# Rescheduling of a two-layer graph kernel: adjacency lead, magnitude and split order, tensor-engine start-up, and the last store

A Trainium2 kernel in raw Bass, reviewed for correctness before it was run.

## The reference

~~~python
import numpy as np
import jax
import jax.numpy as jnp
def _softmax(x, axis=-1):
    return jax.nn.softmax(x, axis=axis)
def _gelu(x):
    return jax.nn.gelu(x, approximate=True)
def _silu(x):
    return jax.nn.silu(x)
def _sigmoid(x):
    return jax.nn.sigmoid(x)
def _layernorm(x, axis=-1, eps=1e-05):
    m = jnp.mean(x, axis=axis, keepdims=True)
    v = jnp.var(x, axis=axis, keepdims=True)
    return (x - m) / jnp.sqrt(v + eps)
def _scatter_add(tgt, idx, src, axis=0):
    return tgt.at[idx].add(src)
def _segment_sum(src, seg, n):
    return jax.ops.segment_sum(src, seg, n)
kernel_name = 'mk_adj_resnorm_d2_adj_r2_579776'
def setup_inputs(seed: int=0):
    np.random.seed(seed)
    _w = jnp.asarray
    def _rec_inputs():
        import jax
        import jax.numpy as jnp
        _gk = jax.random.key(seed)
        x = 7.22e-05 + 1 * jax.random.normal(jax.random.fold_in(_gk, 1), (8, 1024, 256), jnp.float32)
        _w = (1.0 + jnp.arange(1024, dtype=jnp.float32)) ** (-0.5)
        _w = _w / _w.mean()
        _pij = jnp.clip(0.0078125 * _w[:, None] * _w[None, :], 0.0, 1.0)
        _a = jax.random.uniform(jax.random.fold_in(_gk, 2), (8, 1024, 1024)) < _pij
        _a = jnp.logical_or(_a, jnp.swapaxes(_a, -1, -2))
        _a = jnp.logical_or(_a, jnp.eye(1024, dtype=bool))
        _af = _a.astype(jnp.float32)
        _af = _af * jax.random.uniform(jax.random.fold_in(_gk, 3), (8, 1024, 1024), jnp.float32, 0.05, 1)
        adj = _af
        return (x, adj)
    x, adj = _rec_inputs()
    def _L0_gnn_setup():
        import jax, jax.numpy as jnp
        import numpy as np
        key = jax.random.key(seed)
        k1, k2, k3 = jax.random.split(key, 3)
        B, N, F, D = (8, 1024, 256, 256)
        x = jax.random.normal(k1, (B, N, F), dtype=jnp.float32)
        a = jax.random.uniform(k2, (B, N, N), dtype=jnp.float32)
        kernel = jax.random.normal(k3, (F, D), dtype=jnp.float32) * (1.0 / np.sqrt(F))
        return {'x': x, 'a': a, 'kernel': kernel}
    _L0_gnn_all = _L0_gnn_setup()
    _L0_gnn_in = {k: v for k, v in _L0_gnn_all.items() if k in ('kernel',)}
    del _L0_gnn_all
    def _L1_gnn_setup():
        import jax, jax.numpy as jnp
        import numpy as np
        EPS = 1e-06
        key = jax.random.key(seed)
        k1, k2, k3 = jax.random.split(key, 3)
        B, N, F, O = (8, 2048, 256, 256)
        x = jax.random.normal(k1, (B, N, F), dtype=jnp.float32)
        adj = jax.random.uniform(k2, (B, N, N), dtype=jnp.float32)
        W = jax.random.normal(k3, (O, 2 * F), dtype=jnp.float32) * (1.0 / np.sqrt(2 * F))
        return {'x': x, 'adj': adj, 'W': W}
    _L1_gnn_all = _L1_gnn_setup()
    _L1_gnn_in = {k: v for k, v in _L1_gnn_all.items() if k in ('W',)}
    del _L1_gnn_all
    return {'x': x, 'adj': adj, 'L0_gnn_kernel': _L0_gnn_in['kernel'], 'L1_gnn_W': _L1_gnn_in['W']}
def reference(x, adj, L0_gnn_kernel, L1_gnn_W):
    import jax
    import jax.numpy as jnp
    def _L0_gnn_ref(x, a, kernel):
        import jax, jax.numpy as jnp
        import numpy as np
        t = jnp.einsum('bnm,bmf->bnf', a, x)
        out = jnp.einsum('bnf,fd->bnd', t, kernel)
        out = jax.nn.relu(out)
        mask = (jnp.sum((x != 0).astype(jnp.float32), axis=-1, keepdims=True) > 0).astype(jnp.float32)
        return out * mask
    def _L1_gnn_ref(x, adj, W):
        import jax, jax.numpy as jnp
        import numpy as np
        EPS = 1e-06
        deg = jnp.sum(adj, axis=-1, keepdims=True)
        agg = jnp.einsum('bij,bjf->bif', adj, x) / jnp.maximum(deg, EPS)
        cat = jnp.concatenate([x, agg], axis=2)
        out = jnp.einsum('bnf,of->bno', cat, W)
        return jax.nn.relu(out)
    x = _layernorm(x + _L0_gnn_ref(x, adj, L0_gnn_kernel), axis=-1)
    x = _layernorm(x + _L1_gnn_ref(x, adj, L1_gnn_W), axis=-1)
    return x
_drawn_inputs = setup_inputs
def setup_inputs(seed=0):
    import zlib
    import numpy as np
    out = dict(_drawn_inputs(seed))
    spreads = {}
    factors = {}
    for name, (base, spread) in spreads.items():
        noise = np.random.default_rng([zlib.crc32(name.encode()), seed]).standard_normal(out[name].shape)
        drawn = base * np.exp(spread * noise) if base else spread * noise
        out[name] = jnp.asarray(drawn.astype(out[name].dtype))
    for name, factor in factors.items():
        out[name] = (out[name] * factor).astype(out[name].dtype)
    return out
~~~

## The kernel before

This version passed the check below.

~~~python
import concourse.bass as bass
from concourse import mybir
from contextlib import ExitStack
P = 128
def graph_layers(nc: bass.Bass, adjt: bass.AP, x: bass.AP, xt: bass.AP, k0: bass.AP, w1: bass.AP, out: bass.AP):
    fp32, fp16, bf16, u32 = mybir.dt.float32, mybir.dt.float16, mybir.dt.bfloat16, mybir.dt.uint32
    ALU = mybir.AluOpType
    ACT = mybir.ActivationFunctionType
    AX = mybir.AxisListType
    B, T = adjt.shape[0], adjt.shape[1]
    F = x.shape[3]
    FT = F // P
    N = T * P
    LN_EPS = 1e-5
    DEG_EPS = 1e-6
    TOP = 2.0 ** 14
    LEAST = 2.0 ** -59
    EXPONENT = 0x7F800000
    Y_DOWN = 2.0 ** -23
    X1_UP = 2.0 ** 11
    Z_DOWN = 2.0 ** -19
    HALF = T // 2
    AHEAD = 4
    ROWS = [(0,), (1, 2), (3, 4), (5, 6), (7,)] + [()] * 3
    MAGS_EARLY = [(0,), (1,), (2,), (), (), (), (), ()]
    MAGS_LATE = [(), (), (3,), (4,), (5,), (6,), (7,), ()]
    Y_AFTER = [(), (0,), (1,), (2,), (3,), (4, 5), (6, 7), ()]
    SPLITS = {1: 0, 2: 1, 3: 2, 4: 3}
    FIRST_SUMS = (0, 2, 3, 5)
    FIRST_MAXIMA = (1, 4, 6, 7)
    BEFORE = 5
    FIRST_ROWS = HALF
    LATE = range(1, 4)
    ctx = ExitStack()
    with ctx:
        def sb(name, shape, dt=fp32):
            return ctx.enter_context(nc.sbuf_tensor(name, shape, dt))
        def ps(name, dt=fp32):
            return [ctx.enter_context(nc.psum_tensor(f"{name}{i}", [P, 512], dt)) for i in range(2)]
        def sem(name):
            return ctx.enter_context(nc.semaphore(name))
        adj_in = sb("adj_in", [P, T, T * P])
        adj_h, adj_l = sb("adj_h", [P, T, T * P], fp16), sb("adj_l", [P, T, T * P], fp16)
        x_in = sb("x_in", [P, T, F])
        xt_in = sb("xt_in", [P, FT, N])
        xt_h, xt_l = sb("xt_h", [P, FT, N], fp16), sb("xt_l", [P, FT, N], fp16)
        k_in, w_in = sb("k_in", [P, FT, F]), sb("w_in", [P, FT, 2 * F])
        k_h, k_l = sb("k_h", [P, FT, F], fp16), sb("k_l", [P, FT, F], fp16)
        w_h, w_l = sb("w_h", [P, FT, 2 * F], fp16), sb("w_l", [P, FT, 2 * F], fp16)
        ident = sb("ident", [P, P], fp16)
        y_h, y_l = sb("y_h", [P, T, F], fp16), sb("y_l", [P, T, F], fp16)
        z_h, z_l = sb("z_h", [P, T, F + 2], fp16), sb("z_l", [P, T, F], fp16)
        rel = sb("rel", [P, 2, F])
        pre0 = sb("pre0", [P, T, F])
        x1 = sb("x1", [P, T, F])
        x1_h, x1_l = sb("x1_h", [P, T, F], fp16), sb("x1_l", [P, T, F], fp16)
        x1t = sb("x1t", [P, 2, 2, FT, P], fp16)
        u = sb("u", [P, T, F])
        v = sb("v", [P, 2, F])
        pre1 = sb("pre1", [P, 2, F])
        res = sb("res", [P, T, F])
        stats = sb("stats", [P, 2, T, 6])
        moments = sb("moments", [P, 2, T, 2])
        std = sb("std", [P, 2, T])
        rstd = sb("rstd", [P, 2, T])
        eps0, eps1 = sb("eps0", [P, 1]), sb("eps1", [P, 1])
        root_first = sb("root_first", [P, 1])
        deg = sb("deg", [P, T])
        rdeg = sb("rdeg", [P, T])
        OF_X, OF_A, OF_W, OF_K = 0, 1, T + 1, T + 2
        mag, top, power, rec, scale, inv = (sb(n, [P, T + 3]) for n in ("mag", "top", "power", "rec", "scale", "inv"))
        def of(tile, first, count=1):
            return tile[:, first:first + count]
        x_s, k_s, w_s = of(scale, OF_X), of(scale, OF_K), of(scale, OF_W)
        deg_least = sb("deg_least", [P, T])
        abs_out = sb("abs_out", [P, 2, T * P], bf16)
        abs_quarter = sb("abs_quarter", [P, N // 2], bf16)
        abs_row = sb("abs_row", [P, 2, F], bf16)
        abs_out_w = sb("abs_out_w", [P, FT, 2 * F], bf16)
        deg_q, deg_qe = sb("deg_q", [P, 1]), sb("deg_qe", [P, 1])
        row_mag, mask, unmask = sb("row_mag", [P, T]), sb("mask", [P, T]), sb("unmask", [P, T])
        xt_mag, xk_inv = sb("xt_mag", [P, 2 * FT]), sb("xk_inv", [P, 1])
        agg_inv = sb("agg_inv", [P, T])
        agg_ps, uz_ps, y_ps = ps("agg_ps"), ps("uz_ps"), ps("y_ps")
        def x_half(tile, half):
            return tile[:, :, half * N // 2:(half + 1) * N // 2]
        def is_first(b):
            return isinstance(b, int) and b == 0
        def y_banks(b):
            return y_ps + uz_ps
        tr_ps = [ctx.enter_context(nc.psum_tensor(f"tr_ps{i}", [P, 1024], fp16)) for i in range(2)]
        adj_loaded = [sem(f"adj_loaded{i}") for i in range(T)]
        x_loaded, xt_loaded, k_loaded, w_loaded = (sem(f"{n}_loaded") for n in ("x", "xt", "k", "w"))
        xt0_loaded = [sem(f"xt0_loaded{k}") for k in range(FT)]
        stored = [sem(f"stored{i}") for i in range(2)]
        ident_zero, consts = sem("ident_zero"), sem("consts")
        top_ready = sem("top_ready")
        stats_seen, mag_seen = sem("stats_seen"), sem("mag_seen")
        pre0_ready, x1l_ready = sem("pre0_ready"), sem("x1l_ready")
        y_done, agg0_done, agg1_done, tr_done, uz_done = (sem(f"{n}_done") for n in ("y", "agg0", "agg1", "tr", "uz"))
        adj_mag_ready, adjh_ready, xth_ready, kwh_ready = (sem(f"{n}_ready") for n in ("adj_mag", "adjh", "xth", "kwh"))
        yh_ready, zh_ready, u_ready, rel_ready = (sem(f"{n}_ready") for n in ("yh", "zh", "u", "rel"))
        xt_quarter_ready, row_sum_ready = sem("xt_quarter_ready"), sem("row_sum_ready")
        w_mag_ready = sem("w_mag_ready")
        x1h_ready, x1t_ready = sem("x1h_ready"), sem("x1t_ready")
        std_ready = [sem(f"std{n}_ready") for n in range(2)]
        k_mag_ready, x_mag_ready, row_mag_ready = sem("k_mag_ready"), sem("x_mag_ready"), sem("row_mag_ready")
        xt_mag_ready, first_mag_ready = sem("xt_mag_ready"), sem("first_mag_ready")
        scale_step, scale_ready = sem("scale_step"), sem("scale_ready")
        mask_ready, agg_inv_ready, deg_least_ready = sem("mask_ready"), sem("agg_inv_ready"), sem("deg_least_ready")
        kwl_ready, xtl_ready, adjl_ready, yl_ready, zl_ready = (sem(f"{n}_ready") for n in ("kwl", "xtl", "adjl", "yl", "zl"))
        stats_ready = [sem(f"stats{n}_ready") for n in range(2)]
        moments_ready = [sem(f"moments{n}_ready") for n in range(2)]
        rstd_ready = [sem(f"rstd{n}_ready") for n in range(2)]
        x1_ready, deg_ready, rdeg_ready, agg1_free = sem("x1_ready"), sem("deg_ready"), sem("rdeg_ready"), sem("agg1_free")
        xk_inv_ready, unmask_ready, deg_q_ready = sem("xk_inv_ready"), sem("unmask_ready"), sem("deg_q_ready")
        pre1_ready, out_ready = sem("pre1_ready"), sem("out_ready")
        block = ctx.enter_context(nc.Block())
        @block.sync
        def _(sp):
            for h in range(2):
                sp.sem_inc(stored[h], 16)
            sp.dma_start(k_in[:], k0).then_inc(k_loaded, 16)
            for k in range(FT):
                sp.dma_start(xt_in[:, k], xt[0, :, k]).then_inc(xt0_loaded[k], 16)
            for i in range(T):
                sp.dma_start(adj_in[:, i], adjt[0, i]).then_inc(adj_loaded[i], 16)
            sp.dma_start(x_in[:], x[0]).then_inc(x_loaded, 16)
            sp.dma_start(w_in[:], w1).then_inc(w_loaded, 16)
            def load_adj(b, i):
                sp.wait_ge(adjl_ready, (b - 1) * T + i + 1)
                sp.dma_start(adj_in[:, i], adjt[b, i]).then_inc(adj_loaded[i], 16)
            def store_last(b):
                sp.wait_ge(out_ready, (b + 1) * T)
                sp.dma_start(out[b, :, HALF:T], res[:, HALF:T]).then_inc(stored[1], 16)
            def body(b, more):
                sp.wait_ge(xtl_ready, (b + 1) * 2)
                sp.dma_start(xt_in[:], xt[b + 1]).then_inc(xt_loaded, 16)
                for i in range(AHEAD, T):
                    load_adj(b + 1, i)
                sp.wait_ge(pre0_ready, (b + 1) * T)
                sp.dma_start(x_in[:], x[b + 1]).then_inc(x_loaded, 16)
                if more:
                    for i in range(AHEAD):
                        load_adj(b + 2, i)
                store_last(b)
            for i in range(AHEAD):
                load_adj(1, i)
            with sp.Fori(0, B - 2) as b:
                body(b, True)
            body(B - 2, False)
            store_last(B - 1)
            for h in range(2):
                sp.wait_ge(stored[h], 16 * (B + 1))
        @block.gpsimd
        def _(pool):
            nc.gpsimd.memset(ident[:], 0.0).then_inc(ident_zero, 1)
            nc.gpsimd.memset(z_h[:, :, F:F + 2], 1.0).then_inc(consts, 1)
            nc.gpsimd.memset(eps0[:], LN_EPS / X1_UP ** 2).then_inc(consts, 1)
            nc.gpsimd.memset(eps1[:], LN_EPS * X1_UP ** 2).then_inc(consts, 1)
            pool.wait_ge(ident_zero, 1)
            nc.gpsimd.affine_select(out=ident[:], in_=ident[:], compare_op=ALU.not_equal, fill=1.0, base=0,
                                    pattern=[[-1, P]], channel_multiplier=1).then_inc(consts, 1)
            def largest(first, count=1):
                pool.sem_inc(mag_seen, 1)
                nc.gpsimd.partition_all_reduce(of(top, first, count), of(mag, first, count), P,
                                               bass.bass_isa.ReduceOp.max).then_inc(top_ready, 1)
            def largest_data(b):
                pool.wait_ge(adj_mag_ready, (b - 1) * T + len(FIRST_SUMS) + T)
                pool.wait_ge(x_mag_ready, b + 1)
                largest(OF_X, 1 + T)
            def split_x1(b, i):
                pool.wait_ge(x1h_ready, b * T + i + 1)
                nc.gpsimd.tensor_tensor(x1_l[:, i], x1[:, i], x1_h[:, i], ALU.subtract).then_inc(x1l_ready, 1)
            def body(b, more):
                for i in range(T):
                    if more and i == T - 1:
                        largest_data(b + 1)
                    pool.wait_ge(rel_ready, b * T + i + 1)
                    nc.gpsimd.tensor_tensor(pre0[:, i], rel[:, i % 2], x_in[:, i], ALU.add).then_inc(pre0_ready, 1)
                    if i in LATE:
                        split_x1(b, i - 1)
                    if i + 1 not in LATE:
                        split_x1(b, i)
            pool.wait_ge(k_mag_ready, 1)
            largest(OF_K)
            pool.wait_ge(x_mag_ready, 1)
            largest(OF_X)
            pool.wait_ge(adj_mag_ready, sum(i < HALF for i in FIRST_SUMS))
            pool.wait_ge(first_mag_ready, sum(i < HALF for i in FIRST_MAXIMA))
            largest(OF_A, HALF)
            pool.wait_ge(adj_mag_ready, len(FIRST_SUMS))
            pool.wait_ge(first_mag_ready, len(FIRST_MAXIMA))
            largest(OF_A + HALF, HALF)
            pool.wait_ge(w_mag_ready, 1)
            largest(OF_W)
            with pool.Fori(0, B - 1) as b:
                body(b, True)
            body(B - 1, False)
        @block.tensor
        def _(pe):
            def project_y(b, i):
                banks = y_banks(b)
                if not (is_first(b) and i < len(banks)):
                    pe.wait_ge(yl_ready, b * T + i + 1 - len(banks))
                if i % HALF == 0:
                    pe.wait_ge(xtl_ready, 2 * b + i // HALF + 1)
                passes = [(xt_h, k_h), (xt_h, k_l), (xt_l, k_h)]
                for k in range(FT):
                    for n, (a, r) in enumerate(passes):
                        last = nc.tensor.matmul(banks[i % len(banks)][:, 0:F], a[:, k, i * P:(i + 1) * P], r[:, k],
                                                start=(k == 0 and n == 0), stop=(k == FT - 1 and n == 2))
                last.then_inc(y_done, 1)
            def aggregate(i, high, low, wide, done, ks=range(T), parts_ready=None, count=0):
                for k in ks:
                    if parts_ready is not None:
                        pe.wait_ge(parts_ready, count + k + 1)
                    at = slice(k * P, (k + 1) * P)
                    nc.tensor.matmul(agg_ps[i % 2][:, 0:wide], adj_h[:, i, at], high[:, k, 0:wide],
                                     start=(k == 0), stop=False)
                    nc.tensor.matmul(agg_ps[i % 2][:, 0:F], adj_h[:, i, at], low[:, k, 0:F], start=False, stop=False)
                    last = nc.tensor.matmul(agg_ps[i % 2][:, 0:wide], adj_l[:, i, at], high[:, k, 0:wide],
                                            start=False, stop=(k == T - 1))
                if k == T - 1:
                    last.then_inc(done, 1)
            def transpose_x1(b, i):
                pe.wait_ge(x1l_ready, b * T + i + 1)
                for n, part in enumerate((x1_h, x1_l)):
                    for k in range(FT):
                        c = (n * FT + k) * P
                        last = nc.tensor.transpose(tr_ps[i % 2][:, c:c + P], part[:, i, k * P:(k + 1) * P], ident[:])
                last.then_inc(tr_done, 1)
            def project_uz(b, i):
                pe.wait_ge(x1t_ready, b * T + i + 1)
                if i == 0:
                    pe.wait_ge(kwl_ready, 2)
                if i >= 2:
                    pe.wait_ge(zl_ready, b * T + i - 1)
                passes = [(0, w_h), (0, w_l), (1, w_h)]
                for k in range(FT):
                    for n, (part, r) in enumerate(passes):
                        last = nc.tensor.matmul(uz_ps[i % 2][:], x1t[:, i % 2, part, k], r[:, k],
                                                start=(k == 0 and n == 0), stop=(k == FT - 1 and n == 2))
                last.then_inc(uz_done, 1)
            def layer0(b, i):
                pe.wait_ge(adjl_ready, b * T + i + 1)
                if i < 2:
                    pe.wait_ge(agg1_free, b * T + i + 1)
                else:
                    pe.wait_ge(rel_ready, b * T + i - 1)
                if i == 0:
                    aggregate(i, y_h, y_l, F, agg0_done, parts_ready=yl_ready, count=b * T)
                else:
                    aggregate(i, y_h, y_l, F, agg0_done)
            def part_of_layer1(b, i, first, end):
                aggregate(i, z_h, z_l, F + 1, agg1_done, range(first, end), parts_ready=zl_ready, count=b * T)
            def layer1(b, i):
                pe.wait_ge(agg1_free, b * T + i + 1)
                aggregate(i, z_h, z_l, F + 1, agg1_done)
            def body(b, more):
                for i in range(T):
                    layer0(b, i)
                    if i >= 2:
                        transpose_x1(b, i - 2)
                    if i >= 3:
                        project_uz(b, i - 3)
                transpose_x1(b, T - 2)
                pe.wait_ge(rel_ready, b * T + T - 1)
                part_of_layer1(b, 0, 0, 4)
                project_uz(b, T - 3)
                pe.wait_ge(rel_ready, b * T + T)
                part_of_layer1(b, 1, 0, 4)
                transpose_x1(b, T - 1)
                project_uz(b, T - 2)
                part_of_layer1(b, 0, 4, 5)
                part_of_layer1(b, 1, 4, 5)
                project_uz(b, T - 1)
                part_of_layer1(b, 0, 5, 7)
                part_of_layer1(b, 1, 5, 7)
                part_of_layer1(b, 0, 7, 8)
                part_of_layer1(b, 1, 7, 8)
                for i in range(1, T):
                    if i >= 2:
                        layer1(b, i)
                    if more:
                        for t in Y_AFTER[i]:
                            project_y(b + 1, t)
            pe.sem_inc(agg1_free, 2)
            pe.wait_ge(kwl_ready, 1)
            for i in range(T):
                project_y(0, i)
            pe.wait_ge(consts, 4)
            with pe.Fori(0, B - 1) as b:
                body(b, True)
            body(B - 1, False)
        @block.scalar
        def _(act):
            def magnitude(b, i, n, before):
                act.wait_ge(adj_loaded[i], 16 * (b + 1))
                if not (is_first(b) and n < 2):
                    act.wait_ge(adj_mag_ready, before + n - 1)
                nc.scalar.activation(abs_out[:, n % 2], adj_in[:, i], ACT.Abs, accum_out=of(mag, OF_A + i)).then_inc(adj_mag_ready, 1)
            def magnitude_first(i):
                magnitude(0, i, FIRST_SUMS.index(i), 0)
            def magnitude_next(b, i):
                magnitude(b, i, i, (b - 1) * T + len(FIRST_SUMS))
            def split_adj(b, i, first=False):
                if not first:
                    act.wait_ge(agg1_done, (b - 1) * T + i + 1)
                nc.scalar.activation(adj_h[:, i], adj_in[:, i], ACT.Copy, scale=of(scale, OF_A + i)).then_inc(adjh_ready, 1)
            def split_x(b, half):
                if half == 0 and not is_first(b):
                    act.wait_ge(scale_ready, BEFORE + b)
                    act.wait_ge(y_done, b * T)
                nc.scalar.activation(x_half(xt_h, half), x_half(xt_in, half), ACT.Copy, scale=x_s).then_inc(xth_ready, 1)
            def split_y(b, i):
                act.wait_ge(y_done, b * T + i + 1)
                nc.scalar.activation(y_h[:, i], y_banks(b)[i % len(y_banks(b))][:, 0:F], ACT.Copy, scale=Y_DOWN).then_inc(yh_ready, 1)
            def root(b, layer, i):
                act.wait_ge(moments_ready[layer], b * T + i + 1)
                nc.scalar.activation(std[:, layer, i:i + 1], moments[:, layer, i, 1:2], ACT.Sqrt,
                                     bias=(eps1 if layer else eps0)[:],
                                     scale=1.0 if layer else 1.0 / X1_UP ** 2).then_inc(std_ready[layer], 1)
            def split_x1(b, i):
                act.wait_ge(x1_ready, b * T + i + 1)
                nc.scalar.activation(x1_h[:, i], x1[:, i], ACT.Copy).then_inc(x1h_ready, 1)
            def row_sum(b, i):
                act.wait_ge(x_loaded, 16 * (b + 1))
                before = 0 if is_first(b) else (b - 1) * T + FIRST_ROWS
                if not (is_first(b) and i < 2):
                    act.wait_ge(row_sum_ready, before + i - 1)
                nc.scalar.activation(abs_row[:, i % 2], x_in[:, i], ACT.Abs, accum_out=row_mag[:, i:i + 1]).then_inc(row_sum_ready, 1)
            def take_x1t(b, i):
                act.wait_ge(tr_done, b * T + i + 1)
                nc.scalar.activation(x1t[:, i % 2].rearrange("p a k m -> p (a k m)"), tr_ps[i % 2][:, 0:4 * P],
                                     ACT.Copy).then_inc(x1t_ready, 1)
            def take_uz(b, i):
                act.wait_ge(uz_done, b * T + i + 1)
                nc.scalar.activation(u[:, i], uz_ps[i % 2][:, 0:F], ACT.Copy, scale=of(inv, OF_W)).then_inc(u_ready, 1)
                nc.scalar.activation(z_h[:, i, 0:F], uz_ps[i % 2][:, F:2 * F], ACT.Copy, scale=Z_DOWN).then_inc(zh_ready, 1)
            def store_first(b):
                act.wait_ge(out_ready, b * T + HALF)
                act.dma_start(out[b, :, 0:HALF], res[:, 0:HALF]).then_inc(stored[0], 16)
            def relu(b, i):
                act.wait_ge(agg0_done, b * T + i + 1)
                if i == 0:
                    act.wait_ge(agg_inv_ready, b + 1)
                nc.scalar.activation(rel[:, i % 2], agg_ps[i % 2][:, 0:F], ACT.Relu,
                                     scale=agg_inv[:, i:i + 1]).then_inc(rel_ready, 1)
            def body(b, more):
                for i in range(T):
                    if i:
                        relu(b, i)
                    if i in LATE:
                        split_x1(b, i - 1)
                    if i >= 2:
                        take_x1t(b, i - 2)
                    if i >= 3:
                        take_uz(b, i - 3)
                    if more:
                        for t in MAGS_EARLY[i]:
                            magnitude_next(b + 1, t)
                    root(b, 0, i)
                    if more:
                        for t in MAGS_LATE[i]:
                            magnitude_next(b + 1, t)
                    if i == T - 1:
                        take_x1t(b, T - 2)
                    if i + 1 not in LATE:
                        split_x1(b, i)
                take_uz(b, T - 3)
                if more:
                    split_x(b + 1, 0)
                take_x1t(b, T - 1)
                take_uz(b, T - 2)
                take_uz(b, T - 1)
                if more:
                    split_x(b + 1, 1)
                for i in range(T):
                    if i >= 1:
                        root(b, 1, i - 1)
                    if more:
                        for t in Y_AFTER[i]:
                            split_y(b + 1, t)
                        split_adj(b + 1, i)
                        for t in ROWS[i]:
                            row_sum(b + 1, t)
                    if i == T - 2:
                        store_first(b)
                if more:
                    relu(b + 1, 0)
                root(b, 1, T - 1)
            act.wait_ge(consts, 4)
            nc.scalar.activation(root_first[:], eps0[:], ACT.Sqrt)
            act.wait_ge(scale_ready, 1)
            nc.scalar.activation(k_h[:], k_in[:], ACT.Copy, scale=k_s).then_inc(kwh_ready, 1)
            act.wait_ge(xt0_loaded[FT - 1], 16)
            nc.scalar.activation(abs_quarter[:], xt_in[:, FT - 1, N // 2:N], ACT.Abs,
                                 accum_out=xt_mag[:, 2 * FT - 1:2 * FT]).then_inc(xt_quarter_ready, 1)
            magnitude_first(0)
            act.wait_ge(scale_ready, 2)
            split_x(0, 0)
            split_x(0, 1)
            magnitude_first(2)
            magnitude_first(3)
            split_y(0, 0)
            split_y(0, 1)
            act.wait_ge(scale_ready, 3)
            split_adj(0, 0, first=True)
            split_y(0, 2)
            split_y(0, 3)
            magnitude_first(5)
            split_y(0, 4)
            split_y(0, 5)
            split_adj(0, 1, first=True)
            split_y(0, 6)
            split_y(0, 7)
            split_adj(0, 2, first=True)
            for i in range(FIRST_ROWS):
                row_sum(0, i)
            split_adj(0, 3, first=True)
            act.wait_ge(w_loaded, 16)
            nc.scalar.activation(abs_out_w[:], w_in[:], ACT.Abs, accum_out=of(mag, OF_W)).then_inc(w_mag_ready, 1)
            act.wait_ge(scale_ready, 4)
            split_adj(0, 4, first=True)
            relu(0, 0)
            split_adj(0, 5, first=True)
            split_adj(0, 6, first=True)
            act.wait_ge(scale_ready, 5)
            nc.scalar.activation(w_h[:], w_in[:], ACT.Copy, scale=w_s).then_inc(kwh_ready, 1)
            split_adj(0, 7, first=True)
            with act.Fori(0, B - 1) as b:
                body(b, True)
            body(B - 1, False)
        @block.vector
        def _(dve):
            def link(ins, at):
                ins.then_inc(scale_step, 1)
                dve.wait_ge(scale_step, at)
            def scales(n, first, count=1):
                dve.wait_ge(top_ready, n + 1)
                t, p, r = (of(tile, first, count) for tile in (top, power, rec))
                at = n * STEPS
                link(nc.vector.tensor_scalar(r, t, LEAST, None, ALU.max), at + 1)
                link(nc.vector.tensor_scalar(p.bitcast(u32), r.bitcast(u32), EXPONENT, None, ALU.bitwise_and), at + 2)
                link(nc.vector.reciprocal(r, p), at + 3)
                link(nc.vector.tensor_scalar(of(inv, first, count), p, 1.0 / TOP, None, ALU.mult), at + 4)
                nc.vector.tensor_scalar(of(scale, first, count), r, TOP, None, ALU.mult).then_inc(scale_ready, 1)
            STEPS = 4
            def magnitude_first(i):
                dve.wait_ge(adj_loaded[i], 16)
                nc.vector.tensor_reduce(of(mag, OF_A + i), adj_in[:, i], AX.X, ALU.max,
                                        apply_absolute_value=True).then_inc(first_mag_ready, 1)
            def magnitude_x(b, q):
                if is_first(b):
                    dve.wait_ge(xt0_loaded[q // 2], 16)
                else:
                    dve.wait_ge(xt_loaded, 16 * b)
                nc.vector.tensor_reduce(xt_mag[:, q:q + 1], xt_in[:, q // 2, q % 2 * N // 2:(q % 2 + 1) * N // 2], AX.X, ALU.max,
                                        apply_absolute_value=True).then_inc(xt_mag_ready, 1)
            def join_magnitude_x(b):
                dve.wait_ge(xt_mag_ready, (b + 1) * 2 * FT - 1)
                nc.vector.tensor_reduce(of(mag, OF_X), xt_mag[:], AX.X, ALU.max).then_inc(x_mag_ready, 1)
            def split_x(b, half):
                dve.wait_ge(xth_ready, 2 * b + half + 1)
                nc.vector.scalar_tensor_tensor(x_half(xt_l, half), x_half(xt_in, half), x_s, x_half(xt_h, half),
                                               ALU.mult, ALU.subtract).then_inc(xtl_ready, 1)
            def split_adj(b, i):
                dve.wait_ge(adjh_ready, b * T + i + 1)
                nc.vector.scalar_tensor_tensor(adj_l[:, i], adj_in[:, i], of(scale, OF_A + i), adj_h[:, i],
                                               ALU.mult, ALU.subtract).then_inc(adjl_ready, 1)
            def split_y(b, i):
                dve.wait_ge(yh_ready, b * T + i + 1)
                nc.vector.scalar_tensor_tensor(y_l[:, i], y_banks(b)[i % len(y_banks(b))][:, 0:F], Y_DOWN, y_h[:, i],
                                               ALU.mult, ALU.subtract).then_inc(yl_ready, 1)
            def sums(b, layer, i):
                dve.wait_ge((pre0_ready, pre1_ready)[layer], b * T + i + 1)
                nc.vector.bn_stats(stats[:, layer, i], pre1[:, i % 2] if layer else pre0[:, i]).then_inc(stats_ready[layer], 1)
            def variance(b, layer, i):
                dve.wait_ge(stats_ready[layer], b * T + i + 1)
                dve.sem_inc(stats_seen, 1)
                nc.vector.bn_aggr(moments[:, layer, i], stats[:, layer, i]).then_inc(moments_ready[layer], 1)
            def inverse_root(b, layer, i):
                dve.wait_ge(std_ready[layer], b * T + i + 1)
                nc.vector.reciprocal(rstd[:, layer, i:i + 1], std[:, layer, i:i + 1]).then_inc(rstd_ready[layer], 1)
            def norm(b, layer, i):
                dve.wait_ge(rstd_ready[layer], b * T + i + 1)
                if layer and i % HALF == 0:
                    dve.wait_ge(stored[i // HALF], 16 * (b + 1))
                dst, pre, ready = (res[:, i], pre1[:, i % 2], out_ready) if layer else (x1[:, i], pre0[:, i], x1_ready)
                nc.vector.tensor_scalar(dst, pre, moments[:, layer, i, 0:1], rstd[:, layer, i:i + 1],
                                        ALU.subtract, ALU.mult).then_inc(ready, 1)
            def degree(b, i):
                dve.wait_ge(agg1_done, b * T + i + 1)
                nc.vector.tensor_scalar(deg[:, i:i + 1], agg_ps[i % 2][:, F:F + 1], deg_q[:], deg_least[:, i:i + 1],
                                        ALU.mult, ALU.max).then_inc(deg_ready, 1)
            def inverse_degree(b, i):
                dve.wait_ge(deg_ready, b * T + i + 1)
                nc.vector.reciprocal(rdeg[:, i:i + 1], deg[:, i:i + 1]).then_inc(rdeg_ready, 1)
            def divide(b, i):
                dve.wait_ge(rdeg_ready, b * T + i + 1)
                nc.vector.scalar_tensor_tensor(v[:, i % 2], agg_ps[i % 2][:, 0:F], rdeg[:, i:i + 1], u[:, i],
                                               ALU.mult, ALU.add).then_inc(agg1_free, 1)
            def residual(b, i):
                dve.wait_ge(agg1_free, 2 + b * T + i + 1)
                nc.vector.scalar_tensor_tensor(pre1[:, i % 2], v[:, i % 2], 0.0, x1[:, i],
                                               ALU.max, ALU.add).then_inc(pre1_ready, 1)
            def layer_scales(b):
                dve.wait_ge(row_sum_ready, b * T + FIRST_ROWS)
                if is_first(b):
                    dve.wait_ge(row_mag_ready, 1)
                nc.vector.tensor_scalar(mask[:], row_mag[:], 0.0, None, ALU.is_gt).then_inc(mask_ready, 1)
                nc.vector.tensor_scalar(xk_inv[:], of(inv, OF_X), of(inv, OF_K), 1.0 / Y_DOWN, ALU.mult, ALU.mult).then_inc(xk_inv_ready, 1)
                dve.wait_ge(mask_ready, b + 1)
                nc.vector.tensor_tensor(unmask[:], of(inv, OF_A, T), mask[:], ALU.mult).then_inc(unmask_ready, 1)
                dve.wait_ge(xk_inv_ready, b + 1)
                dve.wait_ge(unmask_ready, b + 1)
                nc.vector.tensor_scalar(agg_inv[:], unmask[:], xk_inv[:], None, ALU.mult).then_inc(agg_inv_ready, 1)
            def split_z(b, i):
                dve.wait_ge(zh_ready, b * T + i + 1)
                nc.vector.scalar_tensor_tensor(z_l[:, i], uz_ps[i % 2][:, F:2 * F], Z_DOWN, z_h[:, i, 0:F],
                                               ALU.mult, ALU.subtract).then_inc(zl_ready, 1)
            def body(b, more):
                for i in range(T):
                    sums(b, 0, i)
                    variance(b, 0, i)
                    if i >= 3:
                        split_z(b, i - 3)
                    inverse_root(b, 0, i)
                    norm(b, 0, i)
                    if i == 0:
                        nc.vector.tensor_scalar(deg_least[:], of(scale, OF_A, T), deg_qe[:], None, ALU.mult).then_inc(deg_least_ready, 1)
                    if i + AHEAD < T:
                        split_adj(b, i + AHEAD)
                    if more and 3 <= i < 3 + 2 * FT:
                        magnitude_x(b + 1, i - 3)
                    if more and i == 2 + 2 * FT:
                        join_magnitude_x(b + 1)
                if more:
                    scales(BEFORE + b, OF_X, 1 + T)
                split_z(b, T - 3)
                if more:
                    split_x(b + 1, 0)
                split_z(b, T - 2)
                split_z(b, T - 1)
                for i in range(T):
                    degree(b, i)
                    if i:
                        variance(b, 1, i - 1)
                    inverse_degree(b, i)
                    if more:
                        for t in Y_AFTER[i - 1] if i else ():
                            split_y(b + 1, t)
                    divide(b, i)
                    if i:
                        inverse_root(b, 1, i - 1)
                    residual(b, i)
                    sums(b, 1, i)
                    if i:
                        norm(b, 1, i - 1)
                    elif more:
                        split_x(b + 1, 1)
                    if more and i == T - 2:
                        layer_scales(b + 1)
                    if more and i in SPLITS:
                        split_adj(b + 1, SPLITS[i])
                variance(b, 1, T - 1)
                inverse_root(b, 1, T - 1)
                norm(b, 1, T - 1)
            dve.wait_ge(k_loaded, 16)
            nc.vector.tensor_reduce(of(mag, OF_K), k_in[:], AX.XY, ALU.max, apply_absolute_value=True).then_inc(k_mag_ready, 1)
            scales(0, OF_K)
            for q in range(2 * FT - 1):
                magnitude_x(0, q)
            dve.wait_ge(xt_quarter_ready, 1)
            join_magnitude_x(0)
            dve.wait_ge(kwh_ready, 1)
            nc.vector.scalar_tensor_tensor(k_l[:], k_in[:], k_s, k_h[:], ALU.mult, ALU.subtract).then_inc(kwl_ready, 1)
            scales(1, OF_X)
            magnitude_first(1)
            split_x(0, 0)
            split_x(0, 1)
            split_y(0, 0)
            scales(2, OF_A, HALF)
            split_y(0, 1)
            magnitude_first(4)
            split_y(0, 2)
            split_adj(0, 0)
            split_y(0, 3)
            magnitude_first(6)
            split_y(0, 4)
            split_y(0, 5)
            magnitude_first(7)
            split_y(0, 6)
            split_y(0, 7)
            split_adj(0, 1)
            scales(3, OF_A + HALF, HALF)
            dve.wait_ge(x_loaded, 16)
            nc.vector.tensor_reduce(row_mag[:, FIRST_ROWS:T], x_in[:, FIRST_ROWS:T], AX.X, ALU.max,
                                    apply_absolute_value=True).then_inc(row_mag_ready, 1)
            layer_scales(0)
            split_adj(0, 2)
            scales(4, OF_W)
            split_adj(0, 3)
            dve.wait_ge(scale_ready, 5)
            nc.vector.tensor_scalar(deg_q[:], w_s, Z_DOWN, None, ALU.mult).then_inc(deg_q_ready, 1)
            nc.vector.tensor_scalar(deg_qe[:], w_s, Z_DOWN * DEG_EPS, None, ALU.mult).then_inc(deg_q_ready, 1)
            dve.wait_ge(kwh_ready, 2)
            nc.vector.scalar_tensor_tensor(w_l[:], w_in[:], w_s, w_h[:], ALU.mult, ALU.subtract).then_inc(kwl_ready, 1)
            dve.wait_ge(deg_q_ready, 2)
            with dve.Fori(0, B - 1) as b:
                body(b, True)
            body(B - 1, False)
def kernel(x, adj, L0_gnn_kernel, L1_gnn_W):
    import numpy as np
    import concourse.bacc as bacc
    from concourse.bass_utils import run_bass_kernel_spmd
    x, adj, k0, w1 = (np.asarray(a) for a in (x, adj, L0_gnn_kernel, L1_gnn_W))
    B, N, F = x.shape
    T, FT = N // P, F // P
    arrays = {
        "adjt": adj.reshape(B, T, P, T, P).transpose(0, 1, 4, 3, 2).reshape(B, T, P, T * P),
        "x": x.reshape(B, T, P, F).transpose(0, 2, 1, 3),
        "xt": x.reshape(B, N, FT, P).transpose(0, 3, 2, 1),
        "k0": k0.reshape(FT, P, F).transpose(1, 0, 2),
        "w1": w1.reshape(F, 2, FT, P).transpose(3, 2, 1, 0).reshape(P, FT, 2 * F),
    }
    arrays = {n: np.ascontiguousarray(a) for n, a in arrays.items()}
    nc = bacc.Bacc("TRN2", target_bir_lowering=False, num_devices=1)
    aps = {n: nc.dram_tensor(n, a.shape, mybir.dt.from_np(a.dtype), kind="ExternalInput").ap() for n, a in arrays.items()}
    out = nc.dram_tensor("out", (B, P, T, F), mybir.dt.float32, kind="ExternalOutput").ap()
    graph_layers(nc, aps["adjt"], aps["x"], aps["xt"], aps["k0"], aps["w1"], out)
    result = run_bass_kernel_spmd(nc, [arrays], core_ids=[0]).results[0]["out"]
    return np.ascontiguousarray(result.transpose(0, 2, 1, 3)).reshape(B, N, F)
~~~

## The change

The version shortens the adjacency lead from four row tiles to three. It spreads the remaining low-half splits and the magnitude passes over other steps of the batch loop, so that the vector and scalar engines stall the tensor engine less. A loop of dummy identity matmuls at the start warms the tensor engine's clock while the first loads arrive. After the layer-0 loop the first part of layer 1 runs ahead of a transpose, the weight scale and split come earlier in the prologue, and the final store is cut in two so that most of it leaves before the last tile is normalised.

~~~diff
--- before.py
+++ after.py
@@ -19,18 +19,19 @@
     Y_DOWN = 2.0 ** -23
     X1_UP = 2.0 ** 11
     Z_DOWN = 2.0 ** -19
     HALF = T // 2
-    AHEAD = 4
+    AHEAD = 3
     ROWS = [(0,), (1, 2), (3, 4), (5, 6), (7,)] + [()] * 3
-    MAGS_EARLY = [(0,), (1,), (2,), (), (), (), (), ()]
-    MAGS_LATE = [(), (), (3,), (4,), (5,), (6,), (7,), ()]
+    MAGS_EARLY = [(), (0,), (1,), (), (), (), (7,), ()]
+    MAGS_LATE = [(), (), (2,), (3,), (4, 5), (6,), (), ()]
     Y_AFTER = [(), (0,), (1,), (2,), (3,), (4, 5), (6, 7), ()]
-    SPLITS = {1: 0, 2: 1, 3: 2, 4: 3}
+    SPLITS = {1: 0, 3: 1, 5: 2}
     FIRST_SUMS = (0, 2, 3, 5)
     FIRST_MAXIMA = (1, 4, 6, 7)
     BEFORE = 5
     FIRST_ROWS = HALF
+    WARM_UP = 128
     LATE = range(1, 4)
     ctx = ExitStack()
     with ctx:
         def sb(name, shape, dt=fp32):
@@ -148,11 +149,13 @@
                 load_adj(1, i)
             with sp.Fori(0, B - 2) as b:
                 body(b, True)
             body(B - 2, False)
-            store_last(B - 1)
-            for h in range(2):
-                sp.wait_ge(stored[h], 16 * (B + 1))
+            for first, end in ((HALF, T - 1), (T - 1, T)):
+                sp.wait_ge(out_ready, (B - 1) * T + end)
+                sp.dma_start(out[B - 1, :, first:end], res[:, first:end]).then_inc(stored[1], 16)
+            sp.wait_ge(stored[0], 16 * (B + 1))
+            sp.wait_ge(stored[1], 16 * (B + 2))
         @block.gpsimd
         def _(pool):
             nc.gpsimd.memset(ident[:], 0.0).then_inc(ident_zero, 1)
             nc.gpsimd.memset(z_h[:, :, F:F + 2], 1.0).then_inc(consts, 1)
@@ -263,11 +266,11 @@
                     if i >= 2:
                         transpose_x1(b, i - 2)
                     if i >= 3:
                         project_uz(b, i - 3)
-                transpose_x1(b, T - 2)
                 pe.wait_ge(rel_ready, b * T + T - 1)
                 part_of_layer1(b, 0, 0, 4)
+                transpose_x1(b, T - 2)
                 project_uz(b, T - 3)
                 pe.wait_ge(rel_ready, b * T + T)
                 part_of_layer1(b, 1, 0, 4)
                 transpose_x1(b, T - 1)
@@ -285,12 +288,15 @@
                     if more:
                         for t in Y_AFTER[i]:
                             project_y(b + 1, t)
             pe.sem_inc(agg1_free, 2)
+            pe.wait_ge(consts, 4)
+            with pe.Fori(0, WARM_UP // 8):
+                for _ in range(8):
+                    nc.tensor.matmul(agg_ps[0][:, 0:P], ident[:], ident[:], start=True, stop=True)
             pe.wait_ge(kwl_ready, 1)
             for i in range(T):
                 project_y(0, i)
-            pe.wait_ge(consts, 4)
             with pe.Fori(0, B - 1) as b:
                 body(b, True)
             body(B - 1, False)
         @block.scalar
@@ -424,11 +430,11 @@
             act.wait_ge(scale_ready, 4)
             split_adj(0, 4, first=True)
             relu(0, 0)
             split_adj(0, 5, first=True)
-            split_adj(0, 6, first=True)
             act.wait_ge(scale_ready, 5)
             nc.scalar.activation(w_h[:], w_in[:], ACT.Copy, scale=w_s).then_inc(kwh_ready, 1)
+            split_adj(0, 6, first=True)
             split_adj(0, 7, first=True)
             with act.Fori(0, B - 1) as b:
                 body(b, True)
             body(B - 1, False)
@@ -598,11 +604,10 @@
             dve.wait_ge(x_loaded, 16)
             nc.vector.tensor_reduce(row_mag[:, FIRST_ROWS:T], x_in[:, FIRST_ROWS:T], AX.X, ALU.max,
                                     apply_absolute_value=True).then_inc(row_mag_ready, 1)
             layer_scales(0)
+            scales(4, OF_W)
             split_adj(0, 2)
-            scales(4, OF_W)
-            split_adj(0, 3)
             dve.wait_ge(scale_ready, 5)
             nc.vector.tensor_scalar(deg_q[:], w_s, Z_DOWN, None, ALU.mult).then_inc(deg_q_ready, 1)
             nc.vector.tensor_scalar(deg_qe[:], w_s, Z_DOWN * DEG_EPS, None, ALU.mult).then_inc(deg_q_ready, 1)
             dve.wait_ge(kwh_ready, 2)
~~~

## The check

The check is the build for the chip, then a run in the instruction-level simulator with its race detector on. The run must end, and the outputs must be finite and agree with the reference within bounds. The ways it can end:

A. it passes
B. a data race: two accesses to the same memory (SBUF, PSUM or DRAM) that nothing orders, a PSUM bank conflict among them
C. a semaphore race: a wait that different increments can meet, or an increment or clear that is not ordered with a wait and can change what the wait sees
D. deadlock or hang: instructions wait on each other for ever, whether the build finds the cycle, the simulator stops, or the run times out
E. NaN or inf turns up in an output or on the way
F. wrong values: finite, but they differ from the reference by more than the check allows
G. a read of memory that was never written or still holds another tile's data, or an access out of bounds
H. the build refuses the kernel: no space, an operand or instruction that the hardware rules do not allow, or a check of the builder such as low-precision accumulation
I. the chip stops the program with an error

## The review, before the run

Sizes: T=8, B=8, HALF=4, FT=2.

**Adjacency lead.** The vector prologue now splits tiles 0, 1, 2. `if i + AHEAD < T` splits 3..7 at i=0..4, and `SPLITS = {1: 0, 3: 1, 5: 2}` splits 0, 1, 2 of the next batch. `adjl_ready` therefore still rises in tile order, 8 per batch.
- Sync loads tiles 0..2 one body early and 3..7 in the body. Each load waits `adjl_ready >= (b-1)*T+i+1`, so no `adj_in` tile is overwritten before its split. The scalar reads precede that split through `adjh_ready`.
- `adj_l` reuse is covered: the scalar split waits `agg1_done`, and the vector split waits `adjh_ready`.
- `layer0(b, 3)` now needs the split at vector step 0. That needs only `rel` 0 and root 0. In general layer 0 of tile i needs vector step i-3, so there is no cycle.

**Magnitudes.** The order stays 0, 1, 2, 3, 4, 5, 6, 7, as the count `before + n - 1` and the two `abs_out` slots require.
- Tiles 0..2 are loaded by requests issued in the previous body. Tile 3 (scalar step 3) needs vector step 0. Tiles 4 and 5 (step 4) need vector steps 1 and 2.
- Tile 6 (step 5) needs vector step 3. Tile 7 (step 6, before root 6) needs vector step 4, which needs only scalar work through step 4.
- The pool's wait for `b*T+12` is met before it adds `pre0` 7. The next write of `scale` waits on `top_ready`, which follows tile 7's reload and thus its old split.

**Moved transpose.** `part_of_layer1(b, 0, 0, 4)` waits `zl_ready` up to b*T+4.
- `split_z(b, 3)` sits at vector step 6 and needs `take_uz(b, 3)` at scalar step 6 and `project_uz(b, 3)` at tensor step 6. None of these needs transpose 6, which is first consumed by `take_x1t(b, T - 2)` at scalar step 7, after root 7.
- `tr_ps[0]` is free, since `x1l_ready` for tile 6 follows `take_x1t(b, 4)` in scalar order.
- `x1t[0]` is free, since `project_uz(b, 4)` still precedes transpose 6.

**Prologue.** `scales(4, OF_W)` waits for the fifth `top_ready`. The scalar `w_mag_ready` behind it needs no later vector work. The scales run 0..4 in order, so the `scale_step` counts hold. `w_h` moves ahead of `split_adj(0, 6)`, and `adjh_ready` still counts tiles in order.

**Warm-up.** `ident` is complete under `pe.wait_ge(consts, 4)`, whose four increments are the pool's first work.
- The 128 matmuls write `agg_ps[0][:, 0:P]` with `start=True, stop=True`. No other engine reads that bank before `agg0_done`, and layer 0 restarts it with `start=(k == 0)`.
- The scalar code takes care over repeated writes to `abs_out`, so unsynchronised overwrites on one engine deserve suspicion. On the tensor engine the existing 24-matmul chains already write one bank repeatedly with one increment at the end. The Trainium skill's "TensorE: Matmul & The Clock Gate" states that matmuls start and complete in program order.
- This loop is the place that deserves the least trust, also because it is a second `Fori` on one engine.

**Final store.** `stored[1]` receives 16 at the start, 7×16 from `store_last`, and 2×16 at the end: 160 = 16*(B+2), exactly the wait. `stored[0]` reaches 144 = 16*(B+1).
- The two last transfers share a semaphore, but only their full total is awaited. The Trainium skill's "DMA: Bandwidth & Descriptors" warns about partial waits on a shared count, and there is none here.
- The vector wait for 16*B precedes normalisation of tile 4 in the last batch. Both stores follow tile 6 through `out_ready`, so their increments cannot meet that wait.
- The first store reads `res` 4..6 while tile 7 is written; these are disjoint.

**Banks and numerics.** Six fp32 tensors and two fp16 tensors, one bank each, fill eight banks as before. The arithmetic operations and the accumulation order within each group are unchanged, so the values should match the passing version.

Chances: A 87%, B 4%, C 2%, D 3%, E 0.5%, F 1%, G 0.5%, H 1.5%, I 0.5%.

Forecast: A

## The result

The version passed the check.

## An earlier try

An earlier version of this change deadlocked:

~~~text
DeadlockException: Deadlock detected!
simulate(): machine quiescent with 14 timeline(s) still parked — deadlock:
  core 0 I-1860: parked on SemWait { wait: SyncWait { sync_type: semaphore, id: 124, ant_name: Some("agg0_done"), wait_mode: sem_ge_reg, wait_value: None, wait_reg: Some("Activation_tmp_1774") }, receive_overhead_ns: 4 }
  core 0 I-229: parked on SemWait { wait: SyncWait { sync_type: semaphore, id: 135, ant_name: Some("rel_ready"), wait_mode: sem_ge_reg, wait_value: None, wait_reg: Some("Pool_tmp_226") }, receive_overhead_ns: 35 }
  core 0 I-231: parked on DeviceAcquire { device: Engine { engine: Pool, component: WAIT_STAGE }, role: OTHER, parts: DeviceParts { mask: 65535, mode: 0 } }
  core 0 I-2449: parked on SemWait { wait: SyncWait { sync_type: semaphore, id: 142, ant_name: Some("std1_ready"), wait_mode: sem_ge_reg, wait_value: None, wait_reg: Some("DVE_tmp_2154") }, receive_overhead_ns: 7 }
  core 0 I-2451: parked on DeviceAcquire { device: Engine { engine: DVE, component: WAIT_STAGE }, role: OTHER, parts: DeviceParts { mask: 65535, mode: 0 } }
[cut]
~~~

From that version to this one:

~~~diff
--- before.py
+++ after.py
@@ -20,16 +20,17 @@
     X1_UP = 2.0 ** 11
     Z_DOWN = 2.0 ** -19
     HALF = T // 2
-    AHEAD = 4
+    AHEAD = 3
     ROWS = [(0,), (1, 2), (3, 4), (5, 6), (7,)] + [()] * 3
-    MAGS_EARLY = [(0,), (1,), (2,), (), (), (), (), ()]
-    MAGS_LATE = [(), (), (3,), (4,), (5,), (6,), (7,), ()]
-    Y_AFTER = [(), (0,), (1,), (2,), (3,), (4,), (5, 6), (7,)]
-    SPLITS = {1: 0, 2: 1, 3: 2, 4: 3}
+    MAGS_EARLY = [(), (0,), (1,), (), (), (), (7,), ()]
+    MAGS_LATE = [(), (), (2,), (3,), (4, 5), (6,), (), ()]
+    Y_AFTER = [(), (0,), (1,), (2,), (3,), (4, 5), (6, 7), ()]
+    SPLITS = {1: 0, 3: 1, 5: 2}
     FIRST_SUMS = (0, 2, 3, 5)
     FIRST_MAXIMA = (1, 4, 6, 7)
     BEFORE = 5
     FIRST_ROWS = HALF
+    WARM_UP = 128
     LATE = range(1, 4)
     ctx = ExitStack()
     with ctx:
@@ -149,9 +150,11 @@
             with sp.Fori(0, B - 2) as b:
                 body(b, True)
             body(B - 2, False)
-            store_last(B - 1)
-            for h in range(2):
-                sp.wait_ge(stored[h], 16 * (B + 1))
+            for first, end in ((HALF, T - 1), (T - 1, T)):
+                sp.wait_ge(out_ready, (B - 1) * T + end)
+                sp.dma_start(out[B - 1, :, first:end], res[:, first:end]).then_inc(stored[1], 16)
+            sp.wait_ge(stored[0], 16 * (B + 1))
+            sp.wait_ge(stored[1], 16 * (B + 2))
         @block.gpsimd
         def _(pool):
             nc.gpsimd.memset(ident[:], 0.0).then_inc(ident_zero, 1)
@@ -264,9 +267,9 @@
                         transpose_x1(b, i - 2)
                     if i >= 3:
                         project_uz(b, i - 3)
-                transpose_x1(b, T - 2)
                 pe.wait_ge(rel_ready, b * T + T - 1)
                 part_of_layer1(b, 0, 0, 4)
+                transpose_x1(b, T - 2)
                 project_uz(b, T - 3)
                 pe.wait_ge(rel_ready, b * T + T)
                 part_of_layer1(b, 1, 0, 4)
@@ -286,10 +289,13 @@
                         for t in Y_AFTER[i]:
                             project_y(b + 1, t)
             pe.sem_inc(agg1_free, 2)
+            pe.wait_ge(consts, 4)
+            with pe.Fori(0, WARM_UP // 8):
+                for _ in range(8):
+                    nc.tensor.matmul(agg_ps[0][:, 0:P], ident[:], ident[:], start=True, stop=True)
             pe.wait_ge(kwl_ready, 1)
             for i in range(T):
                 project_y(0, i)
-            pe.wait_ge(consts, 4)
             with pe.Fori(0, B - 1) as b:
                 body(b, True)
             body(B - 1, False)
@@ -425,9 +431,9 @@
             split_adj(0, 4, first=True)
             relu(0, 0)
             split_adj(0, 5, first=True)
-            split_adj(0, 6, first=True)
             act.wait_ge(scale_ready, 5)
             nc.scalar.activation(w_h[:], w_in[:], ACT.Copy, scale=w_s).then_inc(kwh_ready, 1)
+            split_adj(0, 6, first=True)
             split_adj(0, 7, first=True)
             with act.Fori(0, B - 1) as b:
                 body(b, True)
@@ -599,9 +605,8 @@
             nc.vector.tensor_reduce(row_mag[:, FIRST_ROWS:T], x_in[:, FIRST_ROWS:T], AX.X, ALU.max,
                                     apply_absolute_value=True).then_inc(row_mag_ready, 1)
             layer_scales(0)
+            scales(4, OF_W)
             split_adj(0, 2)
-            scales(4, OF_W)
-            split_adj(0, 3)
             dve.wait_ge(scale_ready, 5)
             nc.vector.tensor_scalar(deg_q[:], w_s, Z_DOWN, None, ALU.mult).then_inc(deg_q_ready, 1)
             nc.vector.tensor_scalar(deg_qe[:], w_s, Z_DOWN * DEG_EPS, None, ALU.mult).then_inc(deg_q_ready, 1)
~~~

## Which parts matter

Each of these was run through the same check:

- the change without its part at lines 152 to 270 (from `store_last(B - 1)`) of the kernel before: passed the check
- the change without its part at lines 289 to 289 (from `pe.wait_ge(kwl_ready, 1)`) of the kernel before: passed the check
- the change without its part at lines 292 to 292 (from `pe.wait_ge(consts, 4)`) of the kernel before: passed the check

## Why

**The one line the earlier try isolates.** The two diffs end in the same file. Their removed lines differ only in `Y_AFTER`, so the deadlocked try is the kernel before with that line changed. The table ended in `(4,), (5, 6), (7,)`.

The scalar and tensor loops read `Y_AFTER[i]` for i up to 7. The vector loop reads `Y_AFTER[i - 1] if i else ()`, so it never reaches entry 7. Tile 7 was projected and its high half taken, but `split_y(b + 1, 7)` never ran on the vector engine.

The count follows. `yl_ready` gets 8 in the prologue and 7 in trip b=0, which makes 15. In trip b=1, layer 0 of tile 0 waits inside `aggregate` for `count + k + 1` = 8 + 7 + 1 = 16.

The rest is code order:
- On the tensor engine, `agg0_done` for that tile comes after this wait.
- On the scalar engine, `relu(b + 1, 0)` stands before `root(b, 1, T - 1)` and waits for `agg0_done`.
- On the vector engine, `inverse_root(b, 1, T - 1)` waits for that root, and every later `yl_ready` increment comes after it.

The printed waits on `agg0_done`, `rel_ready` and `std1_ready` fit this. The tensor engine's own line is not among those printed, so its wait on 16 comes from the count. The version under review has `(4, 5), (6, 7), ()`. The vector engine reads all eight tiles and each batch adds 8.

**Adjacency lead.** `AHEAD = 3`, `SPLITS = {1: 0, 3: 1, 5: 2}` and the three prologue splits cover tiles 0 to 2. The test `i + AHEAD < T` covers 3 to 7. `adjl_ready` rises by 8 per batch in tile order, as `load_adj` and `layer0` require. A `split_adj(0, 3)` left in the prologue would have made the count run one ahead of the splits (not run).

**Magnitudes.** Tile 7 of the next batch is reloaded after the vector's step 4, which follows root 4. The scalar engine takes its magnitude in `MAGS_EARLY[6]`, after that root. In `MAGS_EARLY[4]` it would stand before root 4: the scalar engine would wait for a load that waits for a split behind its own next instruction (not run).

**Moved transpose.** `part_of_layer1(b, 0, 0, 4)` needs four `zl_ready` increments of the batch. The fourth comes from `split_z(b, 3)`, whose `project_uz(b, 3)` is already issued at tensor step 6. A range ending at 6 would need tile 5, whose `project_uz(b, T - 3)` comes later on the same engine (not run). The run without lines 152 to 270 shows that neither this move nor the split store is needed for the pass.

**Final store.** `stored[1]` totals 16 + 7×16 + 2×16 = 160 = `16 * (B + 2)`. The old bound of 144 would have let the last wait pass before both transfers were complete (not run).

**Warm-up and constants.** The dummy matmuls write `agg_ps[0]` before anything reads it, and layer 0 restarts with `start=(k == 0)`. Without the inserted block the tensor code has no wait on `consts`, and that run passed. The order is indirect: `act.wait_ge(consts, 4)` precedes `kwh_ready`, which precedes `kwl_ready`. With line 292 kept the run also passed, as did the versions without it, so that wait is not needed for the pass.

**Prologue.** `scales(4, OF_W)` now precedes `split_adj(0, 2)`. The load of `w_in` is queued before `load_adj(1, i)` waits for that split. The reverse order on the sync engine would have closed a cycle (not run).

**Not settled.** The lead, magnitude and prologue changes were not run apart. No run shows whether any part saves time.

## On a chip

The simulator pass says nothing of whether the warm-up pays on a chip. The Trainium skill's page on matmul and the clock gate puts the warm-up at about 3.4 µs of activity in a free-running window and the return to the slow clock at about one idle window, so a long wait on `kwl_ready` after the 128 matmuls could undo it. No chip run or timing is shown.

## The review in hindsight

The forecast was right. The deciding step was the adjacency count: "`adjl_ready` therefore still rises in tile order, 8 per batch", checked against the sync loads, `layer0` and the reuse of `adj_l`. The per-step ordering of tile 7's reload against the scalar roots ruled out a deadlock there. The arithmetic on `stored[1]`, "160 = 16*(B+2), exactly the wait", is correct.

The place named for least trust was the warm-up loop. The run without it also passes, so those runs show no danger there in either direction. They do show something the review did not spell out: the tensor engine's own wait on `consts` is not needed to order `ident` before the transposes. The warm-up matmuls, which run before the wait on `kwl_ready`, do rely on it.

The review did not discuss the order of the weight load and `load_adj(1, i)` on the sync engine, on which the earlier `scales(4, OF_W)` depends. That order is sound, so the conclusion is unaffected. `Y_AFTER`, where the earlier try failed, is unchanged from the passing kernel, and leaving it out was reasonable.

## What to carry to other kernels

When one schedule table is read by several engines, check the index range each engine actually reads. A reader with an offset such as `Y_AFTER[i - 1]` over the same loop range drops the last entry, and one missing increment per batch can stop a loop that counts semaphores. When a prefetch distance changes, recount the prologue, the steady loop and the carried-over table together. Then check, for each step, that no engine waits on work that stands behind a later instruction of its own.
